# A change to a kernel

A Trainium2 kernel in raw Bass. Each change is traced through the code before it is run; then its result is given, and at the end why.

## The inputs

From the reference program:

~~~python
kernel_name = 'mk_lm_tower_d2_tok_ids256_r4_5f1791'
~~~

The reference program's inputs, by name, type and shape:

~~~text
x: int32 [128, 128]
fside_BS_outcomes: float32 [128, 128]
fside_BS_timestamps: float32 [128, 128]
L0_tok_h_q: float32 [25000, 64]
L0_tok_W_o: float32 [1]
L0_tok_W_dt: float32 [1]
L0_tok_W_proj_w: float32 [64, 66]
L0_tok_W_proj_b: float32 [64]
L0_tok_ln_g: float32 [64]
L0_tok_ln_b: float32 [64]
L0_attn_E: float32 [64, 256]
L0_attn_Dx: float32 [256, 64]
L0_attn_Dy: float32 [256, 64]
L0_ffn_gamma: float32 [64]
L0_ffn_beta: float32 [64]
L0_ffn_Wr: float32 [64, 8]
L0_ffn_br: float32 [8]
L0_ffn_W1: float32 [8, 64, 128]
L0_ffn_b1: float32 [8, 128]
L0_ffn_W2: float32 [8, 128, 64]
L0_ffn_b2: float32 [8, 64]
L1_attn_Wq: float32 [64, 64]
L1_attn_bq: float32 [64]
L1_attn_Wk: float32 [64, 64]
L1_attn_bk: float32 [64]
L1_attn_Wv: float32 [64, 64]
L1_attn_bv: float32 [64]
L1_attn_Wo: float32 [64, 64]
L1_attn_bo: float32 [64]
L1_ffn_Wg: float32 [64, 8]
L1_ffn_bg: float32 [8]
L1_ffn_W1: float32 [8, 64, 256]
L1_ffn_b1: float32 [8, 256]
L1_ffn_W2: float32 [8, 256, 64]
L1_ffn_b2: float32 [8, 64]
~~~

## The kernel

This version passes the check below. Parts that the changes do not touch are left out, as marked.

~~~python
from contextlib import ExitStack
import concourse.bass as bass
from concourse import mybir
ALU = mybir.AluOpType
ACT = mybir.ActivationFunctionType
AX = mybir.AxisListType
F32 = mybir.dt.float32
F32R = mybir.dt.float32r
I32 = mybir.dt.int32
U32 = mybir.dt.uint32
P = 128
G = 4
D = 64
N = 256
NCH = N // P
NE = 8
GT = G * P
EPS = 1e-5
DECAY = 0.97
TINY = 1e-12
LAYERS = 2
class Order:
    def __init__(self, eng, sem):
        self.eng, self.sem, self.n = eng, sem, 0
    def one(self):
        self.n += 1
        return 1
    def restart(self):
        if self.n:
            self.eng.wait_ge(self.sem, self.n)
            self.eng.sem_clear(self.sem)
            self.n = 0
class Weights:
    pass
def tower(nc, a, out):
    B = a["x"].shape[0]
    NG = B // G
    TOK = B * P
    NQ = a["L0_tok_h_q"].shape[0]
    H1 = a["L1_ffn_W1"].shape[2]
    ctx = ExitStack()
    with ctx:
        def sb(name, shape, dt=F32):
            return ctx.enter_context(nc.sbuf_tensor(name, shape, dt))
        def ps(name, shape):
            return ctx.enter_context(nc.psum_tensor(name, shape, F32))
        def sem(name):
            return ctx.enter_context(nc.semaphore(name))
        w = Weights()
        w.h_all = sb("h_all", [P, B, D])
        w.gates = [nc.dram_tensor(f"gates{layer}", (NE, TOK), F32).ap() for layer in range(2)]
# ... lines 52 to 56 left out
        w.wproj = sb("wproj", [D + 3, D])
# ... lines 58 to 61 left out
        w.sel_in = sb("sel_in", [P, G, G])
        w.sel_out = sb("sel_out", [G, G, P])
# ... lines 64 to 89 left out
def _setup(nc, a, w, B, NQ, stage):
    def sb(name, shape, dt=F32):
        return stage.enter_context(nc.sbuf_tensor(name, shape, dt))
    def sem(name):
        return stage.enter_context(nc.semaphore(name))
    bank = [stage.enter_context(nc.psum_tensor(f"st_bank{i}", [P, 512], F32)) for i in range(7)]
# ... lines 96 to 119 left out
    def row(ap, n):
        return ap.rearrange("(o d) -> o d", o=1).broadcast_to([n, ap.shape[0]])
    def col(ap):
        return ap.rearrange("(d o) -> d o", o=1)
# ... lines 124 to 153 left out
        rows = slice(half * D, half * D + D)
# ... lines 155 to 165 left out
    ALL = 16 * len(loads)
    with nc.Block() as block:
        @block.sync
        def _(sp):
            with nc.allow_non_contiguous_dma(reason="small weights, once"):
                for dst, src in loads[0::2]:
                    sp.dma_start(dst, src).then_inc(loaded, 16)
        @block.gpsimd
        def _(pool):
            own = Order(pool, g_order)
            nc.gpsimd.memset(w.ident[:], 1.0).then_inc(g_order, own.one())
            nc.gpsimd.memset(w.sel_in[:], 1.0).then_inc(g_order, own.one())
            nc.gpsimd.memset(w.sel_out[:], 1.0).then_inc(g_order, own.one())
            nc.gpsimd.memset(w.mhalf[:], -0.5).then_inc(g_order, own.one())
            nc.gpsimd.memset(w.eps[:], EPS).then_inc(g_order, own.one())
            nc.gpsimd.iota(w.iota_e[:], pattern=[[1, NE]], base=0, channel_multiplier=0,
                           allow_small_or_imprecise_dtypes=True).then_inc(g_order, own.one())
            nc.gpsimd.iota(lnmask[:], pattern=[[1, P]], base=-1, channel_multiplier=-1,
                           allow_small_or_imprecise_dtypes=True).then_inc(g_order, own.one())
            nc.gpsimd.memset(slot[:], DECAY).then_inc(g_order, own.one())
            pool.wait_ge(g_order, own.n)
            nc.gpsimd.affine_select(out=w.ident[:], in_=w.ident[:], compare_op=ALU.is_equal, fill=0.0,
# ... lines 188 to 190 left out
            nc.gpsimd.affine_select(out=w.sel_out[:], in_=w.sel_out[:], compare_op=ALU.is_equal,
                                    fill=0.0, base=0, pattern=[[-1, G], [0, P]], channel_multiplier=1).then_inc(g_order, own.one())
            nc.gpsimd.tensor_scalar(w_full[:], lnmask[:], 0.0, None, ALU.max).then_inc(g_order, own.one())
            pool.wait_ge(g_order, own.n)
            nc.gpsimd.tensor_tensor(slot[:], slot[:], w_full[:], ALU.pow).then_inc(g_order, own.one())
# ... lines 196 to 220 left out
        def _(act):
            with nc.allow_non_contiguous_dma(reason="small weights, once"):
                for dst, src in loads[1::2]:
                    act.dma_start(dst, src).then_inc(loaded, 16)
            act.wait_ge(moved, 1)
            own = Order(act, a_order)
            nc.scalar.activation(logt[:], bank[6][:, 2 * P:3 * P], ACT.Abs).then_inc(a_order, own.one())
            act.wait_ge(a_order, own.n)
            nc.scalar.activation(w.feat_all[:, :, 1], logt[:], ACT.Ln, bias=1.0).then_inc(a_order, own.one())
            act.wait_ge(a_order, own.n)
            nc.scalar.activation(logt[:, 0:1], logt[:, 0:1], ACT.Copy).then_inc(made, 1)
        @block.vector
        def _(dve):
# ... lines 234 to 237 left out
            nc.vector.tensor_copy(natural[:, 0, :], idx_raw[:]).then_inc(built, 1)
            nc.vector.tensor_scalar(w.f0_wr[:], wr0[:], gamma[:, 0:1], None, ALU.mult).then_inc(order, own.one())
            nc.vector.tensor_copy(w.f1_w1_hi[:], w1b[:]).then_inc(order, own.one())
            dve.wait_ge(order, own.n)
            nc.vector.tensor_tensor(w.f1_w1_lo[:], w1b[:], w.f1_w1_hi[:].bitcast(F32), ALU.subtract).then_inc(order, own.one())
            dve.wait_ge(moved, 1)
            nc.vector.tensor_scalar(w.idx_all[:], bank[0][:, 0:P], 0.0, float(NQ - 1), ALU.max, ALU.min).then_inc(order, own.one())
            nc.vector.tensor_copy(w.feat_all[:, :, 0], bank[0][:, P:2 * P]).then_inc(order, own.one())
            for src, hi, lo in ((bank[1][:, 0:N], w.dx_hi, w.dx_lo), (bank[1][:, N:2 * N], w.dy_hi, w.dy_lo),
# ... lines 247 to 249 left out
                nc.vector.tensor_tensor(lo[:], src, hi[:].bitcast(F32), ALU.subtract).then_inc(order, own.one())
            nc.vector.tensor_copy(w.et[:], bank[2][:, 0:P].rearrange("p (c d) -> p c d", c=NCH)).then_inc(order, own.one())
            nc.vector.tensor_copy(w.wproj[0:D + 2, :], bank[2][0:D + 2, P:P + D]).then_inc(order, own.one())
            nc.vector.tensor_copy(w.wv2[:, D:D + 1], bank[3][:, 0:1]).then_inc(order, own.one())
            nc.vector.tensor_copy(w.wv2[:, D + 1:D + 2], bank[3][:, D:D + 1]).then_inc(order, own.one())
# ... lines 255 to 260 left out
            nc.vector.tensor_tensor(w.f0_br[:], bank[4][:, NE:2 * NE], w.f0_br[:], ALU.add).then_inc(order, own.one())
            nc.vector.tensor_scalar(w1a[:], w1a[:], gamma[:, 0:1], None, ALU.mult).then_inc(order, own.one())
            dve.wait_ge(order, own.n)
            nc.vector.tensor_copy(w.f0_w1_hi[:], w1a[:]).then_inc(order, own.one())
# ... lines 265 to 275 left out
            dve.wait_ge(order, own.n)
            nc.vector.tensor_scalar(w.feat_all[:], w.feat_all[:], -5.0, 5.0, ALU.max, ALU.min).then_inc(order, own.one())
            dve.wait_ge(order, own.n)
K = 8
def turns(eng, steps, NG, own):
    lanes = -(-steps // K)
    first = lanes - 1 + (lanes - 1) % 2
    def iteration(it, odd):
        for slot in range(K):
            for lane in reversed(range(lanes)):
                g = it - lane
                if lane * K + slot < steps and not (isinstance(g, int) and not 0 <= g < NG):
                    yield lane * K + slot, g, (odd + lane) % 2
        own.restart()
    for it in range(first):
        yield from iteration(it, it % 2)
    with eng.Fori(first // 2, NG // 2) as pair:
        for u in range(2):
            yield from iteration(pair * 2 + u, u)
    for it in range(NG, NG + lanes - 1):
        yield from iteration(it, it % 2)
def some(count):
    return not (isinstance(count, int) and count <= 0)
def held(eng, value):
    return value if isinstance(value, int) else eng.snap(value)
def parity_count(g, q, each):
    return each * (g // 2 + 1) if isinstance(g, int) else g * (each // 2) + (each - q * (each // 2))
def wide(ap, n):
    return ap.unsqueeze(2).to_broadcast([ap.shape[0], ap.shape[1], n])
def rows(ap, n):
    return ap.unsqueeze(1).to_broadcast([ap.shape[0], n, ap.shape[1]])
(GATHER, T1, PROJ, Z1, STATS2, E2, T2, U,
 S, R, GRAM, A, Z3, T3, Y, V,
 H1, STATS5, V5, Z5, T4, GATE, W, WB,
 _F24, _F25, _F26, F0, F1, F2, F3, F4,
 SUM, _L33, TF) = range(35)
def _layer0(nc, a, w, NG, stage, out):
    def sb(name, shape, dt=F32):
        return stage.enter_context(nc.sbuf_tensor(name, shape, dt))
    def ps(name, shape):
        return stage.enter_context(nc.psum_tensor(name, shape, F32))
    def sem(name):
        return stage.enter_context(nc.semaphore(name))
    xin = [sb(f"xin{q}", [P, G, D + 4]) for q in range(2)]
    idx_g = sb("idx_g", [P, 2, G], I32)
    xt = sb("xt", [D + 3, GT])
    st = {k: sb(f"st{k}", [P, G, 2]) for k in range(1, 6)}
    bn = {k: sb(f"bn{k}", [P, G, 6]) for k in range(1, 6)}
    ve = {k: sb(f"ve{k}", [P, G]) for k in range(1, 6)}
    rs = {k: sb(f"rs{k}", [P, G]) for k in range(1, 6)}
    nb = {k: sb(f"nb{k}", [P, G]) for k in range(1, 6)}
    z = {k: sb(f"z{k}", [P, G, D]) for k in range(1, 6)}
    vn = {k: sb(f"vn{k}", [P, G]) for k in (2, 5)}
    rn = {k: sb(f"rn{k}", [P, G]) for k in (2, 5)}
    rr5 = sb("rr5", [P, G])
    zg = sb("zg", [P, G, D])
    h0 = [sb(f"h0_{q}", [P, G, D]) for q in range(2)]
    h1 = sb("h1", [P, G, D])
    lnv = sb("lnv", [P, G, D])
    split = {k: sb(f"split{k}", [P, G, 2 * D], F32R) for k in (2, 3, 5)}
    et_in = sb("et_in", [P, GT], F32R)
    at_in = sb("at_in", [P, GT], F32R)
    xs = [sb(f"xs{q}", [P, GT], F32R) for q in range(2)]
    u = sb("u", [P, NCH, GT])
    usum = sb("usum", [P, GT])
    m_c, sig, r_c, s_c = (sb(n, [G, P]) for n in ("m_c", "sig", "r_c", "s_c"))
    ab = sb("ab", [P, GT])
    d_in = sb("d_in", [P, NCH, GT])
    x = sb("x", [P, NCH, GT])
    pm = sb("pm", [P, GT])
    y = sb("y", [P, NCH, GT])
    logits, top = sb("logits", [P, G, NE]), sb("top", [P, G, NE])
    ix, ixf = sb("ix", [P, G, NE], U32), sb("ixf", [P, G, 2])
    gap, th, wt2 = sb("gap", [P, G]), sb("th", [P, G]), sb("wt2", [P, G, 2])
    eq = sb("eq", [P, 2, G, NE])
    gate = sb("gate", [P, G, NE])
    gt = sb("gt", [G * NE, P])
    wb = [sb(f"wb{q}", [P, NE // 2, GT]) for q in range(2)]
# ... lines 354 to 356 left out
    p_t, p_tm, p_gr = ps("p_t", [P, 512]), ps("p_tm", [P, 2 * G, D]), ps("p_gr", [P, 512])
    p_u, p_h, p_y = ps("p_u", [P, NCH, GT]), ps("p_h", [P, 2, GT]), ps("p_y", [P, GT])
# ... lines 359 to 364 left out
    z_ready = {k: sem(f"z_ready{k}") for k in range(1, 6)}
# ... lines 366 to 370 left out
    in_ready = {k: sem(f"in_ready{k}") for k in (2, 3, 5)}
    u_psum, u_ready, usum_ready = sem("u_psum"), sem("u_ready"), sem("usum_ready")
    s_ready, r_ready, r_psum, ab_ready = sem("s_ready"), sem("r_ready"), sem("r_psum"), sem("ab_ready")
# ... lines 374 to 380 left out
    d_own, a_own, p_own, t_own, s_own = sem("d_own"), sem("a_own"), sem("p_own"), sem("t_own"), sem("s_own")
    ones_ready = sem("ones_ready")
    stored = sem("stored")
    NPAIR = NE // 2
    def ahead(g, n):
        return min(g + n, NG) if isinstance(g, int) else g + n
    def seqs(g):
        return w.h_all[:, bass.ds(g * G, G), :]
    with nc.Block() as block:
        @block.gpsimd
        def _(pool):
# ... lines 392 to 395 left out
            def power(k, src):
                nc.gpsimd.tensor_tensor(ve[k][:], src, w.eps[:], ALU.add).then_inc(p_own, own.one())
                pool.wait_ge(p_own, own.n)
            for step, g, q in turns(pool, TF + 1, NG, own):
# ... lines 400 to 411 left out
                if step in (PROJ, STATS2, A, V, STATS5):
                    k = {PROJ: 1, STATS2: 2, A: 3, V: 4, STATS5: 5}[step]
                    pool.wait_ge(stats[k], g + 1)
                    power(k, st[k][:, :, 1])
                    nc.gpsimd.tensor_tensor(rs[k][:], ve[k][:], w.mhalf[:], ALU.pow).then_inc(rstd[k], 1)
                if step == Z1:
                    pool.wait_ge(z_ready[1], g + 1)
                    nc.gpsimd.tensor_tensor(zg[:], z[1][:], rows(w.lng[:], G), ALU.mult).then_inc(p_own, own.one())
                    pool.wait_ge(p_own, own.n)
                    nc.gpsimd.tensor_tensor(h0[q][:], zg[:], rows(w.lnb[:], G), ALU.add).then_inc(h0_ready, 1)
                if step in (E2, V5):
                    k = {E2: 2, V5: 5}[step]
# ... lines 424 to 426 left out
                if step == T2:
                    pool.wait_ge(z_ready[2], g + 1)
                    pool.wait_ge(rn_ready[2], g + 1)
                    nc.gpsimd.tensor_tensor(lnv[:], z[2][:], wide(rn[2][:], D), ALU.mult).then_inc(lnv_ready, 1)
                if step == U:
                    pool.wait_ge(u_ready, g + 1)
                    nc.gpsimd.tensor_tensor(usum[:], u[:, 0, :], u[:, 1, :], ALU.add).then_inc(usum_ready, 1)
                if step in (F2, F3, F4, SUM):
                    p = {F2: 1, F3: 2, F4: 3, SUM: 4}[step] - 1
# ... lines 436 to 443 left out
        def _(pe):
            own = Order(pe, t_own)
            def transposes(src, width):
                for j in range(G):
                    last = nc.tensor.transpose(p_t[0:width, j * P:(j + 1) * P], src(j), w.ident[:])
                return last
            def stacked(dst, hi, lo, moving):
                nc.tensor.matmul(dst, hi, moving, start=True, stop=False)
                return nc.tensor.matmul(dst, lo, moving, start=False, stop=True)
            def down(g, p):
                pe.wait_ge(hid_ready, g * NE + (2 * p + 2))
                if some(g * NPAIR + p):
                    pe.wait_ge(part_ready, g * NPAIR + p)
                for half in range(2):
                    last = nc.tensor.matmul(p_y[half * D:half * D + D, :], w.f0_w2[:, 2 * p + half, 0, :],
                                            hid[:, p % 2, half, :], start=True, stop=True)
                last.then_inc(down_psum, 1)
            pe.wait_ge(ones_ready, 1)
            for step, g, q in turns(pe, TF + 1, NG, own):
                if step == T1:
                    pe.wait_ge(gathered[q], parity_count(g, q, 16 * G))
                    pe.wait_ge(feat_ready, g + 1)
                    transposes(lambda j: xin[q][:, j, 0:D + 3], D + 3).then_inc(t1_ready, 1)
                if step == PROJ:
                    pe.wait_ge(xt_ready, g + 1)
                    for j in range(G):
                        last = nc.tensor.matmul(p_tm[:, j, :], xt[:, j * P:(j + 1) * P], w.wproj[:],
                                                start=True, stop=True)
                    last.then_inc(proj_ready, 1)
                if step in (T2, T3, T4):
                    k = {T2: 2, T3: 3, T4: 5}[step]
                    pe.wait_ge(split_ready[k], g + 1)
                    transposes(lambda j: split[k][:, j, :].bitcast(F32), P).then_inc(t_ready[k], 1)
                if step == U:
                    pe.wait_ge(in_ready[2], g + 1)
                    for c in range(NCH):
                        cols = slice(c * P, (c + 1) * P)
                        last = stacked(p_u[:, c, :], w.dx_hi[:, cols], w.dx_lo[:, cols], et_in[:])
                    last.then_inc(u_psum, 1)
                if step == S:
                    pe.wait_ge(usum_ready, g + 1)
                    for j in range(G):
                        last = nc.tensor.matmul(p_gr[0:G, 0:P], w.sel_in[:, j, :], usum[:, j * P:(j + 1) * P],
                                                start=(j == 0), stop=(j == G - 1))
                    last.then_inc(s_ready, 1)
                if step == R:
                    pe.wait_ge(r_ready, g + 1)
                    for j in range(G):
                        last = nc.tensor.matmul(p_gr[:, j * P:(j + 1) * P], w.sel_out[:, j, :], r_c[:],
                                                start=True, stop=True)
                    last.then_inc(r_psum, 1)
                if step == GRAM:
                    pe.wait_ge(x_ready, g + 1)
                    for j in range(G):
                        tile = slice(j * P, (j + 1) * P)
                        for c in range(NCH):
                            last = nc.tensor.matmul(p_gr[:, tile], x[:, c, tile], x[:, c, tile],
                                                    start=(c == 0), stop=(c == NCH - 1))
                    last.then_inc(gram_ready, 1)
                if step == A:
                    pe.wait_ge(pm_ready, g + 1)
                    pe.wait_ge(lnv_ready, g + 1)
                    for j in range(G):
                        last = nc.tensor.matmul(p_gr[:, j * D:(j + 1) * D], pm[:, j * P:(j + 1) * P], lnv[:, j, :],
                                                start=True, stop=True)
                    last.then_inc(a_ready, 1)
                if step == Y:
                    pe.wait_ge(in_ready[3], g + 1)
                    for c in range(NCH):
                        cols = slice(c * P, (c + 1) * P)
                        last = stacked(p_u[:, c, :], w.dy_hi[:, cols], w.dy_lo[:, cols], at_in[:])
                    last.then_inc(y_psum, 1)
                if step == V:
                    pe.wait_ge(y_ready, g + 1)
                    for j in range(G):
                        for c in range(NCH):
                            last = nc.tensor.matmul(p_tm[:, j, :], y[:, c, j * P:(j + 1) * P], w.et[:, c, :],
                                                    start=(c == 0), stop=(c == NCH - 1))
                    last.then_inc(v_ready, 1)
                if step == GATE:
                    pe.wait_ge(in_ready[5], g + 1)
                    pe.wait_ge(z_ready[3], ahead(g, 2))
                    for j in range(G):
                        last = nc.tensor.matmul(p_gr[:, j * NE:(j + 1) * NE],
                                                xs[q][:, j * P:(j + 1) * P].bitcast(F32), w.f0_wr[:],
                                                start=True, stop=True)
                    last.then_inc(logit_psum, 1)
                if step == W:
                    pe.wait_ge(gate_ready, g + 1)
                    nc.tensor.transpose(p_gr[0:G * NE, 0:P], gate[:].rearrange("p g e -> p (g e)"),
                                        w.ident[:]).then_inc(gt_psum, 1)
                if step in (F0, F1, F2, F3, F4):
                    p = step - F0
                    if p:
                        down(g, p - 1)
# ... lines 539 to 543 left out
                if step == TF:
                    pe.wait_ge(acc_ready, g * (NPAIR - 1) + (NPAIR - 1))
                    pe.wait_ge(xt_ready, ahead(g, TF // K + 1))
                    transposes(lambda j: acc[:, j * P:(j + 1) * P], P).then_inc(tf_ready, 1)
        @block.scalar
        def _(act):
            own = Order(act, a_own)
            def normalise(k, src, scale, offset):
                for j in range(G):
                    last = nc.scalar.activation(z[k][:, j, :], src(j), ACT.Identity, scale=scale[:, j:j + 1],
                                                bias=offset[:, j:j + 1])
                last.then_inc(z_ready[k], 1)
            for step, g, q in turns(act, TF + 1, NG, own):
                if step == T1:
                    act.wait_ge(t1_ready, g + 1)
                    nc.scalar.activation(xt[:], p_t[0:D + 3, :], ACT.Identity).then_inc(xt_ready, 1)
                if step == Z1:
                    act.wait_ge(bias[1], g + 1)
                    normalise(1, lambda j: p_tm[:, j, :], rs[1], nb[1])
                if step == E2:
                    act.wait_ge(bias[2], g + 1)
                    normalise(2, lambda j: h0[q][:, j, :], rs[2], nb[2])
                if step == Z3:
                    act.wait_ge(bias[3], g + 1)
                    normalise(3, lambda j: p_gr[:, j * D:(j + 1) * D], rs[3], nb[3])
                if step == H1:
                    act.wait_ge(bias[4], g + 1)
                    normalise(4, lambda j: p_tm[:, j, :], rs[4], nb[4])
                if step == Z5:
                    act.wait_ge(bias[5], g + 1)
                    normalise(5, lambda j: h1[:, j, :], rr5, nb[5])
                if step in (T2, T3, T4):
                    k, dst = {T2: (2, et_in), T3: (3, at_in), T4: (5, xs[q])}[step]
                    act.wait_ge(t_ready[k], g + 1)
                    nc.scalar.activation(dst[:], p_t[:], ACT.Identity).then_inc(in_ready[k], 1)
                if step == U:
                    act.wait_ge(u_psum, g + 1)
                    nc.scalar.activation(u[:], p_u[:], ACT.Relu).then_inc(u_ready, 1)
                if step == R:
                    act.wait_ge(r_psum, g + 1)
                    nc.scalar.activation(ab[:], p_gr[:], ACT.Copy, scale=DECAY).then_inc(ab_ready, 1)
                if step == GATE:
                    act.wait_ge(gap_ready, g + 1)
                    nc.scalar.activation(th[:], gap[:], ACT.Tanh, scale=0.5).then_inc(th_ready, 1)
                if step == W:
                    act.wait_ge(gt_psum, g + 1)
                    if some(g * 16):
                        act.wait_ge(gt_stored, g * 16)
                    nc.scalar.activation(gt[:], p_gr[0:G * NE, 0:P], ACT.Identity).then_inc(a_own, own.one())
                    if some((g - 1) * NPAIR):
                        act.wait_ge(part_ready, (g - 1) * NPAIR)
                    act.wait_ge(a_own, own.n)
                    act.dma_start(w.gates[0][:, bass.ds(g * GT, GT)].rearrange("e (j t) -> j e t", j=G),
                                  gt[:]).then_inc(gt_stored, 16)
                if step in (F0, F1, F2, F3):
                    p = step - F0
                    for half in range(2):
# ... lines 601 to 605 left out
        def _(dve):
            own = Order(dve, d_own)
            def moments(k, src):
                for j in range(G):
                    last = nc.vector.bn_stats(bn[k][:, j, :], src(j))
                last.then_inc(d_own, own.one())
                dve.wait_ge(d_own, own.n)
                for j in range(G):
                    last = nc.vector.bn_aggr(st[k][:, j, :], bn[k][:, j, :])
                last.then_inc(stats[k], 1)
            def offset(k, scale):
                nc.vector.scalar_tensor_tensor(nb[k][:], st[k][:, :, 0], -1.0, scale[:], ALU.mult,
                                               ALU.mult).then_inc(bias[k], 1)
            def normal_variance(k):
                nc.vector.tensor_tensor(vn[k][:], rs[k][:], rs[k][:], ALU.mult).then_inc(d_own, own.one())
                dve.wait_ge(d_own, own.n)
                nc.vector.tensor_tensor(vn[k][:], vn[k][:], st[k][:, :, 1], ALU.mult).then_inc(vn_ready[k], 1)
            def parts(k):
                nc.vector.tensor_copy(split[k][:, :, 0:D], z[k][:]).then_inc(d_own, own.one())
                dve.wait_ge(d_own, own.n)
                nc.vector.tensor_tensor(split[k][:, :, D:2 * D], z[k][:], split[k][:, :, 0:D].bitcast(F32),
                                        ALU.subtract).then_inc(split_ready[k], 1)
            for step, g, q in turns(dve, TF + 1, NG, own):
                if step == PROJ:
                    dve.wait_ge(proj_ready, g + 1)
                    moments(1, lambda j: p_tm[:, j, :])
                if step == STATS2:
                    dve.wait_ge(h0_ready, g + 1)
                    moments(2, lambda j: h0[q][:, j, :])
                if step == A:
                    dve.wait_ge(a_ready, g + 1)
                    moments(3, lambda j: p_gr[:, j * D:(j + 1) * D])
                if step == V:
                    dve.wait_ge(v_ready, g + 1)
                    moments(4, lambda j: p_tm[:, j, :])
                if step == STATS5:
                    dve.wait_ge(h1_ready, g + 1)
                    moments(5, lambda j: h1[:, j, :])
                if step in (Z1, E2, Z3, H1):
                    k = {Z1: 1, E2: 2, Z3: 3, H1: 4}[step]
                    dve.wait_ge(rstd[k], g + 1)
# ... lines 647 to 649 left out
                if step == V5:
                    dve.wait_ge(rstd[5], g + 1)
                    normal_variance(5)
                if step == Z5:
                    dve.wait_ge(rn_ready[5], g + 1)
                    nc.vector.tensor_tensor(rr5[:], rs[5][:], rn[5][:], ALU.mult).then_inc(d_own, own.one())
                    dve.wait_ge(d_own, own.n)
                    offset(5, rr5)
                if step in (T2, T3, T4):
                    k = {T2: 2, T3: 3, T4: 5}[step]
                    dve.wait_ge(z_ready[k], g + 1)
                    parts(k)
                if step == S:
                    dve.wait_ge(s_ready, g + 1)
                    nc.vector.tensor_copy(s_c[:], p_gr[0:G, 0:P]).then_inc(d_own, own.one())
                    dve.wait_ge(d_own, own.n)
                    nc.vector.tensor_tensor_scan(sig[:], s_c[:], s_c[:], 0.0, ALU.max, ALU.max).then_inc(d_own, own.one())
                    dve.wait_ge(d_own, own.n)
                    nc.vector.tensor_scalar(sig[:], sig[:], 1.0 / TINY, 1.0, ALU.mult, ALU.min).then_inc(d_own, own.one())
                    dve.wait_ge(d_own, own.n)
                    nc.vector.tensor_copy(m_c[:, 0:1], s_c[:, 0:1]).then_inc(d_own, own.one())
                    for _ in range(3):
                        nc.vector.scalar_tensor_tensor(m_c[:, 1:P], sig[:, 0:P - 1], DECAY, s_c[:, 1:P],
                                                       ALU.mult, ALU.add).then_inc(d_own, own.one())
                        dve.wait_ge(d_own, own.n)
                        nc.vector.tensor_scalar(sig[:], m_c[:], 1.0 / TINY, 1.0, ALU.mult, ALU.min).then_inc(d_own, own.one())
                        dve.wait_ge(d_own, own.n)
                    nc.vector.scalar_tensor_tensor(m_c[:, 1:P], sig[:, 0:P - 1], DECAY, s_c[:, 1:P],
                                                   ALU.mult, ALU.add).then_inc(d_own, own.one())
                    dve.wait_ge(d_own, own.n)
                    nc.vector.tensor_scalar(m_c[:], m_c[:], TINY, None, ALU.max).then_inc(d_own, own.one())
                    dve.wait_ge(d_own, own.n)
                    nc.vector.reciprocal(r_c[:], m_c[:]).then_inc(r_ready, 1)
                if step == R:
                    dve.wait_ge(ab_ready, g + 1)
                    nc.vector.tensor_tensor(d_in[:], u[:], rows(p_gr[:], NCH), ALU.mult).then_inc(d_own, own.one())
                    dve.wait_ge(d_own, own.n)
                    for c in range(NCH):
                        for j in range(G):
                            tile = slice(j * P, (j + 1) * P)
                            last = nc.vector.tensor_tensor_scan(x[:, c, tile], ab[:, tile], d_in[:, c, tile], 0.0,
                                                                ALU.mult, ALU.add)
                    last.then_inc(x_ready, 1)
                if step == GRAM:
                    dve.wait_ge(gram_ready, g + 1)
                    nc.vector.tensor_tensor(pm[:].rearrange("p (j t) -> p j t", j=G),
                                            p_gr[:].rearrange("p (j t) -> p j t", j=G),
                                            rows(w.decay[:], G), ALU.mult).then_inc(pm_ready, 1)
                if step == Y:
                    dve.wait_ge(y_psum, g + 1)
                    nc.vector.scalar_tensor_tensor(y[:], p_u[:], 0.0, x[:], ALU.max, ALU.mult).then_inc(y_ready, 1)
                if step == H1:
                    dve.wait_ge(z_ready[4], g + 1)
                    nc.vector.tensor_tensor(h1[:], h0[q][:], z[4][:], ALU.add).then_inc(h1_ready, 1)
                    nc.vector.tensor_tensor(seqs(g), h0[q][:], z[4][:], ALU.add).then_inc(d_own, own.one())
                if step == GATE:
                    dve.wait_ge(logit_psum, g + 1)
                    nc.vector.tensor_tensor(logits[:], p_gr[:, 0:G * NE].rearrange("p (j e) -> p j e", j=G),
                                            rows(w.f0_br[:], G), ALU.add).then_inc(d_own, own.one())
                    dve.wait_ge(d_own, own.n)
                    for j in range(G):
                        last = nc.vector.max(top[:, j, :], logits[:, j, :])
                    last.then_inc(d_own, own.one())
                    dve.wait_ge(d_own, own.n)
                    nc.vector.tensor_tensor(gap[:], top[:, :, 0], top[:, :, 1], ALU.subtract).then_inc(gap_ready, 1)
                    for j in range(G):
                        last = nc.vector.max_index(ix[:, j, :], top[:, j, :], logits[:, j, :])
                    last.then_inc(d_own, own.one())
                    dve.wait_ge(d_own, own.n)
                    nc.vector.tensor_copy(ixf[:], ix[:, :, 0:2]).then_inc(d_own, own.one())
                    dve.wait_ge(d_own, own.n)
                    for k in range(2):
                        nc.vector.tensor_tensor(eq[:, k, :, :], rows(w.iota_e[:], G), wide(ixf[:, :, k], NE),
                                                ALU.is_equal).then_inc(d_own, own.one())
                if step == W:
                    dve.wait_ge(th_ready, g + 1)
                    nc.vector.tensor_scalar(wt2[:, :, 0], th[:], 0.5, 0.5, ALU.mult, ALU.add).then_inc(d_own, own.one())
                    nc.vector.tensor_scalar(wt2[:, :, 1], th[:], -0.5, 0.5, ALU.mult, ALU.add).then_inc(d_own, own.one())
                    dve.wait_ge(d_own, own.n)
                    for k in range(2):
                        nc.vector.tensor_tensor(eq[:, k, :, :], eq[:, k, :, :], wide(wt2[:, :, k], NE),
                                                ALU.mult).then_inc(d_own, own.one())
                    dve.wait_ge(d_own, own.n)
                    nc.vector.tensor_tensor(gate[:], eq[:, 0, :, :], eq[:, 1, :, :], ALU.add).then_inc(gate_ready, 1)
                if step in (F1, F2, F3, F4):
                    p = step - F1
                    dve.wait_ge(down_psum, g * NPAIR + (p + 1))
                    if p == 0:
# ... lines 738 to 771 left out
def _layer1(nc, a, w, NG, stage, out):
    def sb(name, shape, dt=F32):
        return stage.enter_context(nc.sbuf_tensor("l1_" + name, shape, dt))
    def ps(name, shape):
        return stage.enter_context(nc.psum_tensor("l1_" + name, shape, F32))
    def sem(name):
        return stage.enter_context(nc.semaphore("l1_" + name))
# ... lines 779 to 781 left out
    rs = {k: sb(f"rs{k}", [P, G]) for k in range(2)}
    nb = {k: sb(f"nb{k}", [P, G]) for k in range(2)}
# ... lines 784 to 806 left out
    p_t, p_sc, p_gr = ps("p_t", [P, 512]), ps("p_sc", [P, 512]), ps("p_gr", [P, 512])
# ... lines 808 to 811 left out
    z_ready = {k: sem(f"z_ready{k}") for k in range(2)}
    split_ready = {k: sem(f"split_ready{k}") for k in range(2)}
    t_ready = {k: sem(f"t_ready{k}") for k in range(2)}
    in_ready = {k: sem(f"in_ready{k}") for k in range(2)}
# ... lines 816 to 824 left out
    d_own, a_own, p_own, t_own, s_own = sem("d_own"), sem("a_own"), sem("p_own"), sem("t_own"), sem("s_own")
    stored = sem("stored")
    NPAIR = NE // 2
    CH = w.f1_w2.shape[2]
    NST = NPAIR * CH
    assert M_FLAST == M_F0 + NST
    H1 = CH * P
    def seqs(g):
        return w.h_all[:, bass.ds(g * G, G), :]
    def ahead(g, n):
        return min(g + n, NG) if isinstance(g, int) else g + n
    with nc.Block() as block:
        @block.gpsimd
        def _(pool):
            own = Order(pool, p_own)
            for step, g, q in turns(pool, M_TF + 1, NG, own):
                if step in (L_STATS, M_STATS):
# ... lines 842 to 844 left out
                    pool.wait_ge(p_own, own.n)
                    nc.gpsimd.tensor_tensor(rs[k][:], ve[k][:], w.mhalf[:], ALU.pow).then_inc(rstd[k], 1)
                if step == L_T:
                    pool.wait_ge(z_ready[0], g + 1)
                    nc.gpsimd.tensor_tensor(seqs(g), seqs(g), rows(w.bo[:], G), ALU.add).then_inc(hb_ready, 1)
                if M_F0 + 2 < step <= M_SUM and (step - M_F0) % CH == 1 % CH:
                    p = (step - M_F0) // CH - 1
# ... lines 852 to 858 left out
        def _(pe):
            own = Order(pe, t_own)
            def transposes(src):
                for j in range(G):
                    last = nc.tensor.transpose(p_t[:, j * P:(j + 1) * P], src(j), w.ident[:])
                return last
            def stacked(dst, hi, lo, moving):
                nc.tensor.matmul(dst, hi, moving, start=True, stop=False)
                return nc.tensor.matmul(dst, lo, moving, start=False, stop=True)
            for step, g, q in turns(pe, M_TF + 1, NG, own):
                if step in (L_T, M_T):
                    k = (L_T, M_T).index(step)
                    pe.wait_ge(split_ready[k], g + 1)
                    if k:
                        pe.wait_ge(in_ready[0], ahead(g, 2))
                    transposes(lambda j: split[k][:, j, :].bitcast(F32)).then_inc(t_ready[k], 1)
                if step == L_QKV:
                    pe.wait_ge(in_ready[0], g + 1)
                    stacked(p_sc[:], w.wqk_hi[:], w.wqk_lo[:], xa[:]).then_inc(qk_psum, 1)
                    for j in range(G):
# ... lines 879 to 888 left out
                if step == L_PT:
                    pe.wait_ge(prob_ready, g + 1)
                    transposes(lambda j: prob[:, j * P:(j + 1) * P]).then_inc(pt_psum, 1)
                if step == L_OUT:
                    pe.wait_ge(pt_ready, g + 1)
# ... lines 894 to 898 left out
                if step == M_GATE:
                    pe.wait_ge(in_ready[1], g + 1)
                    pe.wait_ge(v_ready, ahead(g, 2))
                    for j in range(G):
                        last = nc.tensor.matmul(p_gr[:, j * NE:(j + 1) * NE],
# ... lines 904 to 930 left out
                if step == M_TF:
                    pe.wait_ge(acc_ready, g * (NPAIR - 1) + (NPAIR - 1))
                    pe.wait_ge(pt_ready, ahead(g, M_TF // K))
                    transposes(lambda j: acc[q][:, j * P:(j + 1) * P]).then_inc(tf_ready, 1)
        @block.scalar
        def _(act):
            own = Order(act, a_own)
            for step, g, q in turns(act, M_TF + 1, NG, own):
                if step in (L_Z, M_Z):
# ... lines 940 to 942 left out
                    if step == L_Z:
                        offset = offset0
                        nc.scalar.activation(offset0[:], nb[0][:], ACT.Identity).then_inc(a_own, own.one())
                        act.wait_ge(a_own, own.n)
                    for j in range(G):
                        src = h3[:, j, :] if k else w.h_all[:, bass.ds(g * G + j, 1), :]
                        last = nc.scalar.activation(z[k][:, j, :], src, ACT.Identity, scale=rs[k][:, j:j + 1],
                                                    bias=offset[:, j:j + 1])
                    last.then_inc(z_ready[k], 1)
                if step in (L_T, M_T):
                    k, dst = ((0, xa), (1, xs[q]))[step == M_T]
                    act.wait_ge(t_ready[k], g + 1)
                    nc.scalar.activation(dst[:], p_t[:], ACT.Identity).then_inc(in_ready[k], 1)
                if step == L_QKV:
                    act.wait_ge(qk_psum, g + 1)
# ... lines 958 to 968 left out
                if step == M_GATE:
                    act.wait_ge(gap_ready, g + 1)
                    nc.scalar.activation(th[:], gap[:], ACT.Tanh, scale=0.5).then_inc(th_ready, 1)
                if step == M_W:
                    act.wait_ge(gt_psum, g + 1)
                    if some(g * 16):
                        act.wait_ge(gt_stored, g * 16)
                    nc.scalar.activation(gt[:], p_gr[0:G * NE, 0:P], ACT.Identity).then_inc(a_own, own.one())
                    if some((g - 1) * NPAIR):
                        act.wait_ge(part_ready, (g - 1) * NPAIR)
# ... lines 979 to 991 left out
        def _(dve):
            own = Order(dve, d_own)
            for step, g, q in turns(dve, M_TF + 1, NG, own):
# ... lines 995 to 1011 left out
                if step in (L_T, M_T):
                    k = (L_T, M_T).index(step)
                    dve.wait_ge(z_ready[k], g + 1)
                    nc.vector.tensor_copy(split[k][:, :, 0:D], z[k][:]).then_inc(d_own, own.one())
                    dve.wait_ge(d_own, own.n)
                    nc.vector.tensor_tensor(split[k][:, :, D:2 * D], z[k][:], split[k][:, :, 0:D].bitcast(F32),
                                            ALU.subtract).then_inc(split_ready[k], 1)
                if step == L_QKV:
                    dve.wait_ge(qk_psum, g + 1)
                    nc.vector.tensor_scalar(kt[:], p_sc[D:P, :], w.bqk[D:P, :], None, ALU.add).then_inc(k_ready, 1)
                    dve.wait_ge(v_psum, g + 1)
                    nc.vector.tensor_tensor(vp[:], p_gr[:, 0:G * (D + 2)].rearrange("p (j d) -> p j d", j=G),
                                            rows(w.bv2[:], G), ALU.add).then_inc(v_ready, 1)
                if step == L_SCORE:
                    dve.wait_ge(score_psum, g + 1)
                    nc.vector.reduce_max(top_s[:], p_sc[:].rearrange("p (j t) -> p j t", j=G), AX.X).then_inc(d_own, own.one())
                    dve.wait_ge(d_own, own.n)
                    nc.vector.tensor_scalar(nmax[:], top_s[:], -float(D) ** -0.5, None, ALU.mult).then_inc(top_ready, 1)
                if step == L_PT:
                    dve.wait_ge(prob_ready, g + 1)
                    nc.vector.reciprocal(inv[:], total[:]).then_inc(d_own, own.one())
                    dve.wait_ge(v_ready, g + 1)
                    nc.vector.tensor_scalar(live[:], vp[:, :, D:D + 2], 0.0, None, ALU.not_equal).then_inc(d_own, own.one())
                    dve.wait_ge(d_own, own.n)
                    nc.vector.tensor_tensor(coef[:], live[:, :, 0], live[:, :, 1], ALU.mult).then_inc(d_own, own.one())
# ... lines 1037 to 1047 left out
                if step == M_GATE:
                    dve.wait_ge(logit_psum, g + 1)
                    nc.vector.tensor_tensor(logits[:], p_gr[:, 0:G * NE].rearrange("p (j e) -> p j e", j=G),
                                            rows(w.f1_br[:], G), ALU.add).then_inc(d_own, own.one())
                    dve.wait_ge(d_own, own.n)
                    for j in range(G):
# ... lines 1054 to 1110 left out
def kernel(**inputs):
# ... lines 1112 to 1117 left out
    for name, value in inputs.items():
        value = _np.ascontiguousarray(value)
        arrays[f"in_{name}"] = value
        aps[name] = nc.dram_tensor(f"in_{name}", value.shape, _mybir.dt.from_np(value.dtype), kind="ExternalInput").ap()
    shape = (*inputs["x"].shape, inputs["L0_tok_h_q"].shape[1])
    out = nc.dram_tensor("out", shape, _mybir.dt.float32, kind="ExternalOutput").ap()
# ... lines 1124 to 1126 left out
~~~

## The check

Each version is built for the chip and then run in the instruction-level simulator with its race detector on. The run must end, and the outputs must be finite and agree with the reference within bounds. A version can fail by a data race, a semaphore race, a deadlock, NaN or inf, wrong values, a read of memory that it has not written, or a refusal by the build. The simulator fills memory that was never written with NaN and refuses most reads of bytes that still belong to an earlier tile.

## Change 1, to the kernel above

~~~diff
--- before.py
+++ after.py
@@ -305,10 +305,11 @@
 def rows(ap, n):
     return ap.unsqueeze(1).to_broadcast([ap.shape[0], n, ap.shape[1]])
 (GATHER, T1, PROJ, Z1, STATS2, E2, T2, U,
- S, R, GRAM, A, Z3, T3, Y, V,
- H1, STATS5, V5, Z5, T4, GATE, W, WB,
- _F24, _F25, _F26, F0, F1, F2, F3, F4,
- SUM, _L33, TF) = range(35)
+ _8, S, _10, R, GRAM, A, Z3, T3,
+ Y, V, H1, STATS5, V5, Z5, _22, _23,
+ T4, GATE, W, F0, F1, F2, F3, F4,
+ SUM, _33, TF) = range(35)
+WB = W
 def _layer0(nc, a, w, NG, stage, out):
     def sb(name, shape, dt=F32):
         return stage.enter_context(nc.sbuf_tensor(name, shape, dt))
@@ -338,7 +339,8 @@
     xs = [sb(f"xs{q}", [P, GT], F32R) for q in range(2)]
     u = sb("u", [P, NCH, GT])
     usum = sb("usum", [P, GT])
-    m_c, sig, r_c, s_c = (sb(n, [G, P]) for n in ("m_c", "sig", "r_c", "s_c"))
+    m_c, r_c, s_c = (sb(n, [G, P]) for n in ("m_c", "r_c", "s_c"))
+    sig = sb("sig", [G, P + 1])
     ab = sb("ab", [P, GT])
     d_in = sb("d_in", [P, NCH, GT])
     x = sb("x", [P, NCH, GT])
@@ -467,12 +469,16 @@
                 if step == PROJ:
                     pe.wait_ge(xt_ready, g + 1)
                     for j in range(G):
-                        last = nc.tensor.matmul(p_tm[:, j, :], xt[:, j * P:(j + 1) * P], w.wproj[:],
+                        last = nc.tensor.matmul(p_u[:, 1, j * D:(j + 1) * D], xt[:, j * P:(j + 1) * P], w.wproj[:],
                                                 start=True, stop=True)
                     last.then_inc(proj_ready, 1)
                 if step in (T2, T3, T4):
                     k = {T2: 2, T3: 3, T4: 5}[step]
                     pe.wait_ge(split_ready[k], g + 1)
+                    if step == T3:
+                        pe.wait_ge(in_ready[2], ahead(g, 2))
+                    if step == T4:
+                        pe.wait_ge(in_ready[3], ahead(g, 2))
                     transposes(lambda j: split[k][:, j, :].bitcast(F32), P).then_inc(t_ready[k], 1)
                 if step == U:
                     pe.wait_ge(in_ready[2], g + 1)
@@ -483,13 +489,13 @@
                 if step == S:
                     pe.wait_ge(usum_ready, g + 1)
                     for j in range(G):
-                        last = nc.tensor.matmul(p_gr[0:G, 0:P], w.sel_in[:, j, :], usum[:, j * P:(j + 1) * P],
+                        last = nc.tensor.matmul(p_u[0:G, 0, 0:P], w.sel_in[:, j, :], usum[:, j * P:(j + 1) * P],
                                                 start=(j == 0), stop=(j == G - 1))
                     last.then_inc(s_ready, 1)
                 if step == R:
                     pe.wait_ge(r_ready, g + 1)
                     for j in range(G):
-                        last = nc.tensor.matmul(p_gr[:, j * P:(j + 1) * P], w.sel_out[:, j, :], r_c[:],
+                        last = nc.tensor.matmul(p_u[:, 0, j * P:(j + 1) * P], w.sel_out[:, j, :], r_c[:],
                                                 start=True, stop=True)
                     last.then_inc(r_psum, 1)
                 if step == GRAM:
@@ -522,7 +528,6 @@
                     last.then_inc(v_ready, 1)
                 if step == GATE:
                     pe.wait_ge(in_ready[5], g + 1)
-                    pe.wait_ge(z_ready[3], ahead(g, 2))
                     for j in range(G):
                         last = nc.tensor.matmul(p_gr[:, j * NE:(j + 1) * NE],
                                                 xs[q][:, j * P:(j + 1) * P].bitcast(F32), w.f0_wr[:],
@@ -559,7 +564,7 @@
                     nc.scalar.activation(xt[:], p_t[0:D + 3, :], ACT.Identity).then_inc(xt_ready, 1)
                 if step == Z1:
                     act.wait_ge(bias[1], g + 1)
-                    normalise(1, lambda j: p_tm[:, j, :], rs[1], nb[1])
+                    normalise(1, lambda j: p_u[:, 1, j * D:(j + 1) * D], rs[1], nb[1])
                 if step == E2:
                     act.wait_ge(bias[2], g + 1)
                     normalise(2, lambda j: h0[q][:, j, :], rs[2], nb[2])
@@ -581,7 +586,7 @@
                     nc.scalar.activation(u[:], p_u[:], ACT.Relu).then_inc(u_ready, 1)
                 if step == R:
                     act.wait_ge(r_psum, g + 1)
-                    nc.scalar.activation(ab[:], p_gr[:], ACT.Copy, scale=DECAY).then_inc(ab_ready, 1)
+                    nc.scalar.activation(ab[:], p_u[:, 0, :], ACT.Copy, scale=DECAY).then_inc(ab_ready, 1)
                 if step == GATE:
                     act.wait_ge(gap_ready, g + 1)
                     nc.scalar.activation(th[:], gap[:], ACT.Tanh, scale=0.5).then_inc(th_ready, 1)
@@ -625,10 +630,12 @@
                 dve.wait_ge(d_own, own.n)
                 nc.vector.tensor_tensor(split[k][:, :, D:2 * D], z[k][:], split[k][:, :, 0:D].bitcast(F32),
                                         ALU.subtract).then_inc(split_ready[k], 1)
+            nc.vector.memset(sig[:, 0:1], 0.0).then_inc(d_own, own.one())
+            dve.wait_ge(d_own, own.n)
             for step, g, q in turns(dve, TF + 1, NG, own):
                 if step == PROJ:
                     dve.wait_ge(proj_ready, g + 1)
-                    moments(1, lambda j: p_tm[:, j, :])
+                    moments(1, lambda j: p_u[:, 1, j * D:(j + 1) * D])
                 if step == STATS2:
                     dve.wait_ge(h0_ready, g + 1)
                     moments(2, lambda j: h0[q][:, j, :])
@@ -661,28 +668,21 @@
                     parts(k)
                 if step == S:
                     dve.wait_ge(s_ready, g + 1)
-                    nc.vector.tensor_copy(s_c[:], p_gr[0:G, 0:P]).then_inc(d_own, own.one())
-                    dve.wait_ge(d_own, own.n)
-                    nc.vector.tensor_tensor_scan(sig[:], s_c[:], s_c[:], 0.0, ALU.max, ALU.max).then_inc(d_own, own.one())
-                    dve.wait_ge(d_own, own.n)
-                    nc.vector.tensor_scalar(sig[:], sig[:], 1.0 / TINY, 1.0, ALU.mult, ALU.min).then_inc(d_own, own.one())
-                    dve.wait_ge(d_own, own.n)
-                    nc.vector.tensor_copy(m_c[:, 0:1], s_c[:, 0:1]).then_inc(d_own, own.one())
-                    for _ in range(3):
-                        nc.vector.scalar_tensor_tensor(m_c[:, 1:P], sig[:, 0:P - 1], DECAY, s_c[:, 1:P],
-                                                       ALU.mult, ALU.add).then_inc(d_own, own.one())
+                    nc.vector.tensor_copy(s_c[:], p_u[0:G, 0, 0:P]).then_inc(d_own, own.one())
+                    dve.wait_ge(d_own, own.n)
+                    nc.vector.tensor_tensor_scan(m_c[:], s_c[:], s_c[:], 0.0, ALU.max, ALU.max).then_inc(d_own, own.one())
+                    for _ in range(4):
                         dve.wait_ge(d_own, own.n)
-                        nc.vector.tensor_scalar(sig[:], m_c[:], 1.0 / TINY, 1.0, ALU.mult, ALU.min).then_inc(d_own, own.one())
+                        nc.vector.tensor_scalar(sig[:, 1:P + 1], m_c[:], DECAY / TINY, None, ALU.mult).then_inc(d_own, own.one())
                         dve.wait_ge(d_own, own.n)
-                    nc.vector.scalar_tensor_tensor(m_c[:, 1:P], sig[:, 0:P - 1], DECAY, s_c[:, 1:P],
-                                                   ALU.mult, ALU.add).then_inc(d_own, own.one())
+                        nc.vector.scalar_tensor_tensor(m_c[:], sig[:, 0:P], DECAY, s_c[:], ALU.min, ALU.add).then_inc(d_own, own.one())
                     dve.wait_ge(d_own, own.n)
                     nc.vector.tensor_scalar(m_c[:], m_c[:], TINY, None, ALU.max).then_inc(d_own, own.one())
                     dve.wait_ge(d_own, own.n)
                     nc.vector.reciprocal(r_c[:], m_c[:]).then_inc(r_ready, 1)
                 if step == R:
                     dve.wait_ge(ab_ready, g + 1)
-                    nc.vector.tensor_tensor(d_in[:], u[:], rows(p_gr[:], NCH), ALU.mult).then_inc(d_own, own.one())
+                    nc.vector.tensor_tensor(d_in[:], u[:], rows(p_u[:, 0, :], NCH), ALU.mult).then_inc(d_own, own.one())
                     dve.wait_ge(d_own, own.n)
                     for c in range(NCH):
                         for j in range(G):
@@ -712,6 +712,7 @@
                     last.then_inc(d_own, own.one())
                     dve.wait_ge(d_own, own.n)
                     nc.vector.tensor_tensor(gap[:], top[:, :, 0], top[:, :, 1], ALU.subtract).then_inc(gap_ready, 1)
+                if step == W:
                     for j in range(G):
                         last = nc.vector.max_index(ix[:, j, :], top[:, j, :], logits[:, j, :])
                     last.then_inc(d_own, own.one())
@@ -721,7 +722,6 @@
                     for k in range(2):
                         nc.vector.tensor_tensor(eq[:, k, :, :], rows(w.iota_e[:], G), wide(ixf[:, :, k], NE),
                                                 ALU.is_equal).then_inc(d_own, own.one())
-                if step == W:
                     dve.wait_ge(th_ready, g + 1)
                     nc.vector.tensor_scalar(wt2[:, :, 0], th[:], 0.5, 0.5, ALU.mult, ALU.add).then_inc(d_own, own.one())
                     nc.vector.tensor_scalar(wt2[:, :, 1], th[:], -0.5, 0.5, ALU.mult, ALU.add).then_inc(d_own, own.one())
~~~

### Trace

1. The hunks in order.
- Step table: S=9, R=11, GRAM=12, A=13, Z3=14, T3=15, Y=16, V=17, H1=18, STATS5=19, V5=20, Z5=21, T4=24, GATE=25, W=26, F0..F4=27..31, SUM=32, TF=34; WB becomes W.
- `sig` grows to [G, P+1].
- PE PROJ writes `p_u[:, 1, ...]`. T3 gains a wait on `in_ready[2]`, T4 a wait on `in_ready[3]`.
- PE S and R write `p_u[..., 0, ...]`. GATE loses its `z_ready[3]` wait.
- ACT Z1 reads p_u bank 1, and ACT R reads p_u bank 0.
- DVE: memset of `sig[:, 0:1]`, PROJ moments from p_u, a rewritten S chain, R from p_u, and max_index, ixf and eq moved from GATE to W.

2. The order that `turns` yields. 35 steps and K=8 give 5 lanes, and `for lane in reversed(range(lanes))` puts the oldest group first in each slot. Iteration `it`:
- slot 0: SUM(it-4), T4(it-3), Y(it-2), GATHER(it)
- slot 1: GATE(it-3), V(it-2), S(it-1), T1(it)
- slot 2: TF(it-4), W(it-3), H1(it-2), PROJ(it)
- slot 3: F0(it-3), STATS5(it-2), R(it-1), Z1(it)
- slot 4: F1(it-3), V5(it-2), GRAM(it-1), STATS2(it)
- slot 5: F2(it-3), Z5(it-2), A(it-1), E2(it)
- slot 6: F3(it-3), Z3(it-1), T2(it)
- slot 7: F4(it-3), T3(it-1), U(it).
The names count to 35, so the unpack is sound.

3. p_u, [P, 2, 512] fp32, two banks. PE writers in program order are Y(it-2) on both banks, S(it-1) on bank 0, PROJ(it) on bank 1, R(it-1) on bank 0, U(it) on both. Each handover needs its reader to have finished.
- Y(it-2) to S(it-1): the reader is DVE `y[:], p_u[:]`, which increments `y_ready`. PE V(it-2) stands between them with `pe.wait_ge(y_ready, g + 1)`. Closed.
- S to R: DVE copies `s_c` from bank 0, then reaches `r_ready`, and PE R waits on it. Closed.
- PROJ to U on bank 1: PE U waits `in_ready[2]`, which depends on z2, h0 and z1, so both ACT Z1 and the DVE moments are over. Closed.
- R to U on bank 0: DVE `d_in` precedes `x_ready`, and PE GRAM(it-1) in slot 4 waits on that. Closed.

4. U(it) to Y(it-1), the next writer in slot 0 of iteration it+1. Does anything make PE wait for ACT's `activation(u[:], p_u[:], ACT.Relu).then_inc(u_ready, 1)`? In the table before the change, S(g) came between U(g) and Y(g), and its `usum_ready` wait carried `u_ready` through the pool. Now S(it) is in slot 1, after Y(it-1).

5. By hand at the first occurrence. In iteration 1 slot 7, PE issues T3(0), then U(1), whose last matmul increments `u_psum` to 2. Iteration 2 slot 0 holds no SUM and no T4, because both groups are negative. PE therefore meets Y(0) at once: `pe.wait_ge(in_ready[3], g + 1)` asks for 1. ACT in slot 7 runs T3(0) first (lane 1), incrementing `in_ready[3]` to 1, and only then U(1) with `act.wait_ge(u_psum, g + 1)`. The value 1 says nothing about the U(1) read. PE may write both banks of p_u with `w.dy_hi` products while ACT reads the same banks for `u`.

6. A middle trip: could T4(it-2), which now precedes Y(it-1), close it? Its waits are `split_ready[5] >= it-1` and `in_ready[3] >= it`. The first comes from DVE T4, fed by ACT Z5(it-2) in slot 5 of iteration it, before ACT U(it). The second comes from ACT T3(it-1), also before ACT U(it). Neither covers the read. `own.restart()` waits only on the engine's own semaphore. Lines 539 to 543 sit after the F-step `down` call and no F step exists in iteration 1 or 2, so they do not help the first occurrence. DVE has no U step in the printed code. The pool's `u_ready` wait reaches PE at the earliest through `usum_ready` at S. The access is unordered. The Trainium skill states that a TensorE write and a ScalarE read on the same bank and quadrant at once is a PSUM collision, and that engines have separate instruction streams ordered only by semaphores.

7. p_t. T2(it) to T3(it-1): the new wait is `in_ready[2] >= it+1`, met by ACT T2(it) in slot 6, earlier on ACT, so there is no cycle. T3 to T4: `in_ready[3] >= it-1` for T4(it-3), met in the previous iteration. T4 to T1: GATE waits `in_ready[5]`. T1 to TF: `xt_ready` with ahead 5. TF's reader lies in left-out lines.

8. p_gr. Writers are GATE(it-3), W(it-3), GRAM(it-1), A(it-1). GATE lost `z_ready[3]`; T4 of the same group waits `in_ready[3]` for T3, which follows Z3 of that group through z3 and `split`. Closed. W to GRAM: ACT's W copy is waited by `act.wait_ge(a_own, own.n)` before ACT R, whose `ab_ready` leads to `x_ready`. Closed.

9. h0[q]. DVE H1(it-2) reads it in slot 2, and pool Z1(it) rewrites it in slot 3. PROJ's `moments` waits `d_own` in full, which includes the `seqs(g)` add, before `bias[1]` lets ACT and the pool go. Closed. `x` is read by DVE Y(g) in slot 0 of iteration g+2 and rewritten by DVE R(g+1) in slot 3 after a d_own wait in between. Closed.

10. The S chain. `sig` column 0 is zeroed and waited on before the loop, so `m_c[:, 0]` is min(0, DECAY) + s_c. Other columns give min(m·DECAY/TINY, DECAY) + s, equal to DECAY·min(m/TINY, 1) + s. Four rounds match three plus one. Each dependent pair has a d_own wait. No value fault.

11. W on DVE: ix, ixf and eq are built from `top` and `logits` of GATE(g), one slot earlier, with DVE's next GATE an iteration later. `th` is waited on afterwards. Sound. The DMA lines for wb at WB are left out, so that move is not judged.

12. Weighing. The only fault established is Y(it-1) overwriting p_u against ACT's U(it) read, first at Y(0) against U(1). No wait orders them on any schedule, and PE has nothing else to do between the two, so real overlap is likely. Wrong values in `u` could follow, but the race detector should report the access first. The forecast is a data race on the p_u banks.

Verdict before the run: it fails with a data race (chance of passing: 4 in 100).

### Result

The version failed with a data race.

~~~text
PsumBankConflict: PSUM bank conflict (core 0): Activation READ(p_u) and the earlier PE WRITE(p_u) both use PSUM bank 3, partitions 0-31, and nothing orders them: the earlier instruction is PE instruction #81 and engine Activation is only synchronized with PE instructions through #79.
Prior Instruction I-771 :  PE Matmult out=[dt.float32@p_u_set:[[1024, 128], [1, 512]]] in=[dt.float32r@at_in_set:[[512, 128], [1, 512]], dt.float32r@dy_lo_set:[[256, 128], [1, 128]]] start_tensor_calc=False stop_tensor_calc=True tile_size=(128, 128) tile_position=(0, 0) 
Current Instruction I-1512 : ACT Activation wait:S[u_psum]>=2 out=[dt.float32@u_set:[[1024, 128], [1, 1024]]] in=[dt.float32@p_u_set:[[1024, 128], [1, 1024]], 0, 1, 0] func=ActivationFunctionType.Relu  update:S[u_ready]++1
~~~

## Trying a fix

Steps 4 and 5 found it: the dy_lo matmul I-771, PE #81, is Y(0), and the Relu I-1512 at `u_psum` 2 is U(1), synchronized through #79 only. Y(g) must wait until ACT has read U(g+1), capped at the last group.

~~~diff
--- before.py
+++ after.py
@@ -516,4 +516,5 @@
                 if step == Y:
                     pe.wait_ge(in_ready[3], g + 1)
+                    pe.wait_ge(u_ready, ahead(g, 2))
                     for c in range(NCH):
                         cols = slice(c * P, (c + 1) * P)
~~~

`u_ready` reaches g + 2 when ACT has finished U(g+1), whose matmuls PE issued one slot earlier, so the wait orders both banks without a cycle. `ahead` caps it at NG in the drain. The next increment needs PE's later U, so no semaphore race arises. The printed handovers of p_tm, p_gr, p_t and lnv trace closed. The remaining risk is the left-out WB, hidden-layer and TF lines under the new table. Chance of passing: 86 in 100.

The patched version passed the check.

The pass confirms that the wait on `u_ready` closes the fault and, in the simulator, that no second one was hidden; the patched version was not run on a chip. The patch cures the fault and keeps the new step table. It gives up only the unordered overlap of Y's matmuls with ACT's read of `p_u`, which was the fault.

## Why change 1 failed

The deciding rule is in the Trainium skill's PSUM page: a TensorE write and a ScalarE access in one bank and quadrant must be ordered. In the passing kernel S(g) lay between U(g) and the next Y, and its `usum_ready` wait carried `u_ready` to PE through the pool.

On a chip an overlap would raise a collision and give wrong data, and even without overlap `u` could be taken from Y's products; not run.

The trace in hindsight. Steps 4 to 6 decided the case and hold. Step 8 closes A to GATE with the wrong group if its "that group" is GATE's own: the last p_gr reader before GATE(g) is Z3(g+1), and what covers it is that T4(g) waits `in_ready[3]` for `ahead(g, 2)`, so for T3(g+1). The handover is closed. Step 9's conclusion for `x` holds, and semaphores carry it: DVE's Y(g) increments `y_ready`, PE V(g) waits on it, and DVE waits `v_ready` at V(g), before R(g+1). The failing result shows only the first occurrence, where PE issues neither T4 nor an F step before Y(0); what step 6 says of a middle trip rests on the code alone. Step 7 left the reader of TF, and step 11 the DMAs for wb at WB, to lines not printed; the pass of the patched version reports no fault there in the simulator.

To carry over. When a pipeline's step table is renumbered, list again for each shared PSUM bank the program order of its writers, and check that the next writer is ordered, directly or through other engines, after every earlier access by another engine to that bank and quadrant, whatever the columns, since a wait formerly carried by a step between them may now come too late.
